# Decoder layer with state-space mixer, cross-attention and routed experts

A Trainium2 kernel in raw Bass, and a series of changes to it. Each change is traced through the code, then its result is given.

The kernel works on 32 sequences of 128 tokens in eight groups of four. A first phase applies a layer norm, input projection, causal convolution, gated scan and output projection; a second applies cross-attention and writes one row of `2 * D` values per token to `rows_dram`; a third assigns tokens to 39 expert slots, gathers each slot's rows, runs a two-layer expert and scatters the result to `out`. Each engine has its own program, and named semaphores with rising counts order every hand-over between them. The eight PSUM banks and fixed SBUF regions are reused from group to group and slot to slot, with four gather places in `slot_rows` and two output places in `o_d`.

## The inputs

The reference program's inputs, by name, type and shape:

~~~text
x: float32 [32, 128, 256]
ctx_512: float32 [32, 128, 128]
L0_attn_in_proj_w: float32 [1024, 256]
L0_attn_conv_w: float32 [512, 1, 4]
L0_attn_conv_b: float32 [512]
L0_attn_x_proj_w: float32 [32, 512]
L0_attn_dt_proj_w: float32 [512, 16]
L0_attn_dt_proj_b: float32 [512]
L0_attn_D_param: float32 [512]
L0_attn_out_proj_w: float32 [256, 512]
L0_xattn_Wq: float32 [256, 256]
L0_xattn_bq: float32 [256]
L0_xattn_Wk: float32 [128, 256]
L0_xattn_bk: float32 [256]
L0_xattn_Wv: float32 [128, 256]
L0_xattn_bv: float32 [256]
L0_ffn_centroids: float32 [8, 256]
L0_ffn_ln_g: float32 [8, 256]
L0_ffn_ln_b: float32 [8, 256]
L0_ffn_w1: float32 [8, 1024, 256]
L0_ffn_b1: float32 [8, 1024]
L0_ffn_w2: float32 [8, 256, 1024]
L0_ffn_b2: float32 [8, 256]
~~~

## The kernel

This version passes the check below. Parts that the changes do not touch are left out, as marked.

~~~python
from contextlib import ExitStack
import concourse.bass as bass
from concourse import mybir
F32 = mybir.dt.float32
F32R = mybir.dt.float32r
I32 = mybir.dt.int32
ALU = mybir.AluOpType
ACT = mybir.ActivationFunctionType
X = mybir.AxisListType.X
P = 128
EPS = 1e-5
def decoder_program(nc, x, ctx, ctx_t, in_w_t, dt_w_t, dt_b, out_w_t, wq_t, wk_t, wv, bv, lane_w,
                    w1_t, w2_t, b2, out):
    NB, T, D = x.shape
    C = ctx.shape[2]
    DI = out_w_t.shape[0]
    NS = dt_w_t.shape[0]
    E, _, F = w1_t.shape
    assert T == P and C == P and NS <= 31
    KD, KI, KF = D // P, DI // P, F // P
    GB = 4
    G = NB // GB
    GT = GB * T
    TILES = NB
    SLOTS = TILES + E - 1
    RING = 4
    SP_ = 40
    assert SLOTS <= SP_ and G == 8 and E == G and KI == GB and SLOTS % RING == 3
    rows_dram = nc.dram_tensor("token_rows", (NB * T, 2 * D), F32, kind="Internal").ap()
    with ExitStack() as stack:
        def sb(name, cols, dt=F32):
            return stack.enter_context(nc.sbuf_tensor(name, [P, cols], dt))
        def sem(name):
            return stack.enter_context(nc.semaphore(name))
        def split(ap, n):
            return ap.rearrange("p (n w) -> p n w", n=n)
        bank = [stack.enter_context(nc.psum_tensor(f"bank{i}", [P, 512], F32)) for i in range(8)]
# ... lines 38 to 45 left out
        def piece(n):
            a = cols[0]
            cols[0] += n
            return small[:, a:a + n]
# ... lines 50 to 72 left out
        L = take(lane_sb[:, :], lane_parts)
        conv_w_sb, conv_b_sb, d_sb, xpw_sb = split(L["conv_w"], KI), L["conv_b"], L["d"], split(L["xp"], KI)
        bq_sb, bk_sb, cent_sb = L["bq"], L["bk"], split(L["cent"], KD)
        WEIGHTS_AT = 98272
        class Placed:
            def __init__(self, at):
                self.at = at
            def __call__(self, name, n, dt=F32):
                t = nc.alloc_sbuf_tensor_at(name, [P, n], dt, offset=self.at)
                self.at += 4 * ((n + 7) // 8 * 8)
                return t[:, :]
# ... lines 84 to 101 left out
        alpha_all = put("alpha_all", GT)
        diag = put("diag", GT)
        outw_sb = split(put("outw", KI * D), KI)
        assert put.at <= weights_end
        B = take(arena[:, :], [("row", GB * 2 * D), ("xlT", KD * GT), ("pr", GT), ("xn", GB * D), ("xnT", KD * GT),
# ... lines 107 to 113 left out
        wq_sb, wk_sb, wqk = split(B["gT"], KD), split(B["wk"], KD), split(B["wqk"], KD)
        Dm = take(arena[:, :], [("rows", RING * 2 * D), ("xT", KD * P), ("h", F), ("hT0", F), ("hT1", F),
                                ("o", 2 * D), ("b2", E * D)])
        b2_sb = split(Dm["b2"], E)
        slot_rows = split(Dm["rows"], RING)
        xT_d = split(Dm["xT"], KD)
        hT_d = [split(Dm["hT0"], KF), split(Dm["hT1"], KF)]
        o_d = split(Dm["o"], 2)
        Cm = take(x_flat[:, :], [("lo_hot", TILES * P), ("hi_hot", TILES * SP_), ("hi_val", TILES * 2 * SP_)])
# ... lines 123 to 128 left out
        Im = take(iotas[:, :], [("e8", E), ("k128", TILES), ("lane", P), ("slot", SP_), ("tok", TILES)])
        gather_cols, scatter_cols = sb("gather_cols", RING, I32), sb("scatter_cols", 2, I32)
        gather_col = [gather_cols[:, k:k + 1] for k in range(RING)]
        scatter_col = [scatter_cols[:, k:k + 1] for k in range(2)]
        idx = sb("idx", 4 * TILES + 3 * SP_, I32)
        pos_i, hi_i, lo_i = (idx[:, k * TILES:(k + 1) * TILES] for k in range(3))
        gather_i, scatter_i, expert_i = (idx[:, 4 * TILES + k * SP_:4 * TILES + (k + 1) * SP_] for k in range(3))
        names = """ld_x0 ld_x1 ld_x ld_inw ld_lane ld_dt ld_outw ld_wb ld_ct ld_c ld_w1 ld_w2 ld_b2
            fills_set dt_zeroed ident_set consts_set neg_d_set dt_rowsum dt_rounded dt_split inw_hi_set inw_lo_set
            a_transposed a_xnT_hi a_xnT_lo a_x_done a_z_done a_first_tap a_taps a_xs a_gz
            a_xp_done a_b_hi a_b_lo a_dt_done a_abs a_exp a_ln a_twice_relu a_sp_sum a_exp_a a_exp_a1 a_alpha a_diag
            a_alpha_rows a_alpha_copied a_alpha_zeroed a_u a_scan a_y a_gated a_out_done a_resid
            b_prep b_prep_copied b_transposed b_xnT_ready b_q_done b_q_ready b_scores b_max b_top b_neg b_probs b_rcp
            b_prT_done b_prT_ready b_g_done b_gT_ready b_v_done b_xbv b_x2 b_nbias b_xhat b_xl_transposed b_xlT_ready
            b_stage_done b_stage_copied b_base b_rows_out
            c_step c_ealpha c_prefix c_slots c_map
            d_gather_col d_scatter_col d_xT_done d_xT_ready d_h_done d_h_copied d_hT_done d_hT_act d_hT_dve d_y_done d_yb
            d_o_ready d_scattered_0 d_scattered_1""".split()
        S = {n: sem(n) for n in names}
        lns = [{k: sem(f"ln{i}_{k}") for k in ("stats", "aggr", "eps", "rstd", "out")} for i in range(3)]
        gath = [sem(f"d_gathered_{i}") for i in range(RING)]
        scat = [S[f"d_scattered_{i}"] for i in range(2)]
        def ln_stats(dve, which, g):
            stats, mv, var, _ = ln_tmp[which]
            s = lns[which]
            dve.nop(nofuse=True)
            for j in range(GB):
                nc.vector.bn_stats(stats[:, j, :], x_flat[:, bass.ds(g * (GB * D) + j * D, D)]).then_inc(s["stats"], 1)
            for j in range(GB):
                dve.wait_ge(s["stats"], GB * g + j + 1)
                dve.nop(nofuse=True)
                nc.vector.bn_aggr(mv[:, j, :], stats[:, j, :]).then_inc(s["aggr"], 1)
            dve.wait_ge(s["aggr"], GB * g + GB)
            if which == 2:
                nc.vector.tensor_scalar(var[:, GB:2 * GB], mv[:, :, 1], 1 + EPS, EPS * EPS, ALU.mult, ALU.add)
            nc.vector.tensor_scalar(var[:, 0:GB], mv[:, :, 1], EPS, None, ALU.add).then_inc(s["eps"], 1)
        def ln_rstd(pool, which, g):
            _, _, var, rstd = ln_tmp[which]
            s = lns[which]
            pool.wait_ge(s["eps"], g + 1)
            nc.gpsimd.tensor_tensor(rstd, var, mhalf[:, 0:var.shape[1]], ALU.pow).then_inc(s["rstd"], 1)
        def ln_apply(dve, which, g, rstd, src, dst, done):
            mv = ln_tmp[which][1]
            for j in range(GB):
                nc.vector.tensor_scalar(dst(j), src(j), mv[:, j, 0:1], rstd[:, j:j + 1],
                                        ALU.subtract, ALU.mult).then_inc(done, 1)
        def x_tile(g, j):
            return x_flat[:, bass.ds(g * (GB * D) + j * D, D)]
        PEEL = 4
        LOOP = SLOTS // RING * RING
        block = stack.enter_context(nc.Block())
        @block.sync
        def _(sp_):
# ... lines 182 to 194 left out
            sp_.dma_start(B["wv"], wv).then_inc(S["ld_wb"], 16)
            sp_.dma_start(B["bv"], bv.rearrange("(o n) -> o n", o=1).broadcast_to([P, D])).then_inc(S["ld_wb"], 16)
            ctv = ctx_t.rearrange("b c t -> c b t")
            cv = ctx.rearrange("b t c -> t b c")
            sp_.dma_start(split(cT_sb, GB), ctv[:, 0:GB, :]).then_inc(S["ld_ct"], 16)
            sp_.dma_start(c_sb, cv[:, 0:GB, :]).then_inc(S["ld_c"], 16)
            def expert_weights(e):
                sp_.dma_start(split(w1_sb[:, bass.ds(e * (KD * F), KD * F)], KD),
                              w1_t[bass.ds(e, 1)].rearrange("o (k p) f -> p (o k) f", p=P)).then_inc(S["ld_w1"], 16)
                sp_.dma_start(split(w2_sb[:, bass.ds(e * (KF * D), KF * D)], KF),
                              w2_t[bass.ds(e, 1)].rearrange("o (k p) d -> p (o k) d", p=P)).then_inc(S["ld_w2"], 16)
            def next_ct(g):
                sp_.wait_ge(S["b_scores"], g + 1)
                sp_.dma_start(split(cT_sb, GB), ctv[:, bass.ds((g + 1) * GB, GB), :]).then_inc(S["ld_ct"], 16)
            def next_c(g):
                sp_.wait_ge(S["b_g_done"], g + 1)
                sp_.dma_start(c_sb, cv[:, bass.ds((g + 1) * GB, GB), :]).then_inc(S["ld_c"], 16)
            def rows_out(g):
                sp_.wait_ge(S["b_xhat"], GB * g + GB)
                sp_.wait_ge(S["b_base"], GB * g + GB)
                sp_.dma_start(rows_dram.rearrange("(b t) w -> t b w", t=T)[:, bass.ds(g * GB, GB), :],
                              B["row"].rearrange("p (j w) -> p j w", j=GB)).then_inc(S["b_rows_out"], 16)
# ... lines 217 to 228 left out
            sp_.wait_ge(S["b_rows_out"], 16 * G)
            sp_.dma_start(b2_sb, b2.rearrange("(o e) d -> o e d", o=1).broadcast_to([P, E, D])).then_inc(S["ld_b2"], 16)
        @block.gpsimd
        def _(pool):
            nc.gpsimd.memset(dtw_raw, 0.0).then_inc(S["dt_zeroed"], 1)
            nc.gpsimd.memset(mhalf, -0.5).then_inc(S["fills_set"], 1)
            nc.gpsimd.memset(ones[:, :], 1.0).then_inc(S["fills_set"], 1)
            nc.gpsimd.memset(b_stack.bitcast(F32), 0.0).then_inc(S["fills_set"], 1)
            pool.wait_ge(S["fills_set"], 3)
# ... lines 238 to 245 left out
            pool.wait_ge(S["fills_set"], 5)
            def gated(g, par):
                for c in range(KI):
                    pool.wait_ge(S["a_y"], KI * g + c + 1)
                    nc.gpsimd.tensor_tensor(yv[:, c, :], yv[:, c, :], gz[par][:, c, :], ALU.mult) \
                        .then_inc(S["a_gated"], 1)
            ln_rstd(pool, 0, 0)
            ln_rstd(pool, 0, 1)
            for name, base, step, per_lane in (("e8", -E, 1, 0), ("k128", 0, P, 0), ("lane", 0, 1, 0),
                                               ("slot", 0, 1, 0), ("tok", 1, P, 1)):
                nc.gpsimd.iota(Im[name], pattern=[[step, Im[name].shape[1]]], base=base, channel_multiplier=per_lane,
                               allow_small_or_imprecise_dtypes=True).then_inc(S["consts_set"], 1)
            ln_rstd(pool, 0, 2)
            gated(0, 0)
# ... lines 260 to 268 left out
            def add_bv(g):
                pool.wait_ge(lns[1]["out"], GB * g + GB)
                pool.nop(nofuse=True)
                for j in range(GB):
                    nc.gpsimd.tensor_tensor(x_tile(g, j), x_tile(g, j), B["bv"], ALU.add).then_inc(S["b_xbv"], 1)
            def base_rows(g):
                if not isinstance(g, int) or g > 0:
                    pool.wait_ge(S["b_rows_out"], 16 * g)
                for j in range(GB):
                    pool.wait_ge(lns[2]["out"], GB * g + j + 1)
                    pool.nop(nofuse=True)
                    nc.gpsimd.tensor_tensor(row[:, j, 1, :], x_tile(g, j), xlB[:, j, :], ALU.add) \
                        .then_inc(S["b_base"], 1)
            def rstd_b(g):
                pool.wait_ge(lns[1]["out"], GB * g)
                ln_rstd(pool, 1, g)
            rstd_b(1)
            pool.wait_ge(S["ld_wb"], 16 * 4)
            add_bv(0)
            rstd_b(2)
            def step_b(i, has_next, has_stats):
                if has_stats:
                    rstd_b(i + 3)
                if has_next:
                    add_bv(i + 1)
                ln_rstd(pool, 2, i)
                base_rows(i)
            step_b(0, True, True)
            with pool.Fori(1, G - 3) as i:
                step_b(i, True, True)
            step_b(G - 3, True, False)
            step_b(G - 2, True, False)
            step_b(G - 1, False, False)
            def gather(s, k):
                nc.gpsimd.tensor_copy(gather_col[k], gather_i[:, bass.ds(s, 1)]).then_inc(S["d_gather_col"], 1)
                pool.wait_ge(S["d_gather_col"], s + 1)
                pool.nop(nofuse=True)
                nc.gpsimd.indirect_dma_start(
                    out=slot_rows[:, k, :], out_offset=None, in_=rows_dram,
                    in_offset=bass.IndirectOffsetOnAxis(ap=gather_col[k], axis=0)).then_inc(gath[k], 16)
            def scatter(s, k):
                pool.wait_ge(S["d_o_ready"], s + 1)
                pool.nop(nofuse=True)
                nc.gpsimd.tensor_copy(scatter_col[k], scatter_i[:, bass.ds(s, 1)]).then_inc(S["d_scatter_col"], 1)
                pool.wait_ge(S["d_scatter_col"], s + 1)
                pool.nop(nofuse=True)
                nc.gpsimd.indirect_dma_start(
                    out=out.rearrange("b t d -> (b t) d"), in_=o_d[:, k, :], in_offset=None,
                    out_offset=bass.IndirectOffsetOnAxis(ap=scatter_col[k], axis=0),
                    bounds_check=NB * T - 1, oob_is_err=False).then_inc(scat[k], 16)
            pool.wait_ge(S["b_rows_out"], 16 * G)
            pool.wait_ge(S["b_stage_copied"], G + 3)
            pool.wait_ge(S["c_map"], 1)
            for s in range(RING):
                gather(s, s)
            pool.wait_ge(S["c_map"], 2)
            def serve(s, k, more=True):
                scatter(s, k % 2)
                if more:
                    gather(s + RING, k)
            with pool.Fori(0, LOOP // RING - 1) as it:
                for k in range(RING):
                    serve(RING * it + k, k)
            for s in range(LOOP - RING, SLOTS):
                serve(s, s % RING, s + RING < SLOTS)
            pool.wait_ge(scat[0], 16 * ((SLOTS + 1) // 2))
            pool.wait_ge(scat[1], 16 * (SLOTS // 2))
        @block.tensor
        def _(pe):
            matmul = nc.tensor.matmul
            def transpose_xn(g):
                pe.wait_ge(lns[0]["out"], GB * g + GB)
                for k in range(KD):
                    if not isinstance(g, int) or g > 0:
                        pe.wait_ge(S["a_gz"], KI * (g - 1) + k + 1)
                    for j in range(GB):
                        mm = nc.tensor.transpose(bank[k][:, j * P:(j + 1) * P], xnA[:, j, k * P:(k + 1) * P], ident[:, :])
                    mm.then_inc(S["a_transposed"], 1)
            def in_proj(g, c, first_col, to, done):
# ... lines 348 to 355 left out
            def x_part(g):
                for c in range(KI):
                    if not isinstance(g, int) or g > 0:
                        pe.wait_ge(S["a_abs"], GB * (g - 1) + c + 1)
                    in_proj(g, c, 0, bank[2 + c][:, :], S["a_x_done"])
            def z_part(g, resid_before=True):
                for c in range(KI):
                    if c >= 2:
# ... lines 364 to 366 left out
                    in_proj(g, c, DI, bank[c][:, :], S["a_z_done"])
            def x_proj(g, par):
                for c in range(KI):
                    pe.wait_ge(S["a_xs"], KI * g + c + 1)
                    mm = matmul(bank[6][0:NS, :], xpw_sb[:, c, :], xs[par][:, c, :], start=(c == 0), stop=(c == KI - 1))
                mm.then_inc(S["a_xp_done"], 1)
            def dt_proj(g):
                pe.wait_ge(S["a_b_hi"], 2 * g + 2)
                pe.wait_ge(S["a_b_lo"], g + 1)
                for j in range(GB):
                    if j < 2:
                        pe.wait_ge(S["a_gz"], KI * g + j + 3)
                    tokens = b_stack[:, j * P:(j + 1) * P]
                    matmul(bank[2 + j][:, :], tokens, dtw_stack[:, 0:DI], start=True, stop=True).then_inc(S["a_dt_done"], 1)
                for j in range(GB):
                    mm = matmul(bank[6][:, 2 * j:2 * j + 2], b_stack[:, j * P:(j + 1) * P], dtw_stack[:, DI:DI + 2],
                                start=True, stop=True)
                mm.then_inc(S["a_dt_done"], 1)
            def alpha_rows(g):
                for j in range(GB):
                    pe.wait_ge(S["a_diag"], GB * g + j + 1)
                    mm = matmul(bank[7][:, j * P:(j + 1) * P], ones[:, :], diag[:, j * P:(j + 1) * P],
                                start=True, stop=True)
                mm.then_inc(S["a_alpha_rows"], 1)
            def out_proj(g):
                pe.wait_ge(S["a_gated"], KI * g + KI)
                for j in range(GB):
                    for c in range(KI):
                        mm = matmul(bank[j // 2][:, (j % 2) * D:(j % 2) * D + D],
                                    yv[:, c, j * P:(j + 1) * P], outw_sb[:, c, :], start=(c == 0), stop=(c == KI - 1))
                    mm.then_inc(S["a_out_done"], 1)
            def step_a(g, par, has_prev=True, has_next=True):
                x_proj(g, par)
                if has_next:
                    transpose_xn(g + 1)
                dt_proj(g)
                if has_next:
                    x_part(g + 1)
                if has_prev:
                    out_proj(g - 1)
# ... lines 407 to 441 left out
            def transpose_b(src, done):
                for k in range(KD):
                    for j in range(GB):
                        mm = nc.tensor.transpose(bank[k][:, j * P:(j + 1) * P], src[:, j, k * P:(k + 1) * P], ident[:, :])
                    mm.then_inc(done, 1)
            def xn_t(n):
                pe.wait_ge(lns[1]["out"], GB * n + GB)
                transpose_b(xnB, S["b_transposed"])
            def xl_t(n, n_xn):
                pe.wait_ge(lns[2]["out"], GB * n + GB)
                pe.wait_ge(S["b_xnT_ready"], KD * n_xn)
                transpose_b(xlB, S["b_xl_transposed"])
            def q_part(n):
                pe.wait_ge(S["b_xnT_ready"], KD * n + KD)
                for k in range(KD):
                    mm = matmul(bank[4][:, :], wqk[:, k, :], xnTB[:, k, :], start=(k == 0), stop=(k == KD - 1))
                mm.then_inc(S["b_q_done"], 1)
# ... lines 459 to 465 left out
            def probs_t(i):
                pe.wait_ge(S["b_probs"], GB * i + GB)
                for j in range(GB):
                    mm = nc.tensor.transpose(bank[6][:, j * P:(j + 1) * P], pr[:, j, :], ident[:, :])
                mm.then_inc(S["b_prT_done"], 1)
# ... lines 471 to 478 left out
            def v_part(i):
                pe.wait_ge(S["b_gT_ready"], i + 1)
                for j in range(GB):
                    if j % 2 == 0 and (not isinstance(i, int) or i > 0):
                        pe.wait_ge(S["b_x2"], GB * (i - 1) + j + 2)
                    matmul(bank[2 + j // 2][:, (j % 2) * D:(j % 2) * D + D], B["gT"][:, j * P:(j + 1) * P],
                           B["wv"], start=True, stop=True).then_inc(S["b_v_done"], 1)
            def stage(n, with_shift=True, with_aff=True):
                if with_shift:
                    pe.wait_ge(S["b_xnT_ready"], KD * n + KD)
# ... lines 489 to 510 left out
            stage(1, with_aff=False)
            def step_b(i, has_prev=True, has_next=True, has_stage=True, has_xn=True):
                probs_t(i)
                if has_next:
                    scores(i + 1)
                if has_xn:
                    xn_t(i + 2)
                g_part(i, i + 2)
                if has_prev:
                    xl_t(i - 1, i + 3 if has_xn else G)
                v_part(i)
                if has_stage:
                    stage(i + 2, with_shift=has_xn, with_aff=has_prev)
                if has_xn:
                    q_part(i + 2)
            step_b(0, has_prev=False)
            with pe.Fori(1, G - 3) as i:
                step_b(i)
            step_b(G - 3)
            step_b(G - 2, has_xn=False)
            step_b(G - 1, has_next=False, has_xn=False)
            pe.wait_ge(S["b_xlT_ready"], KD * (G - 1))
            xl_t(G - 1, G)
            pe.wait_ge(S["b_stage_copied"], G + 2)
            stage(G + 2, with_shift=False)
            pe.wait_ge(S["c_step"], 5)
            matmul(bank[0][:, 0:TILES * E], before[:, :], Rm["hot"], start=True, stop=True)
            matmul(bank[1][:, 0:TILES * E], ones[:, :], Rm["hot"], start=True, stop=True).then_inc(S["c_prefix"], 1)
            for j in range(TILES):
                pe.wait_ge(S["c_slots"], j // GB + 1)
                mm = matmul(bank[2][:, 0:2 * SP_], split(Cm["lo_hot"], TILES)[:, j, :],
                            split(Cm["hi_val"], TILES)[:, j, :], start=(j == 0), stop=(j == TILES - 1))
            mm.then_inc(S["c_prefix"], 1)
            def xT(s, k, turn):
                pe.wait_ge(gath[k], 16 * turn + 16)
                if not isinstance(s, int) or s > 0:
                    pe.wait_ge(S["d_xT_ready"], KD * s)
                for d in range(KD):
                    mm = nc.tensor.transpose(bank[0][:, d * P:(d + 1) * P], slot_rows[:, k, d * P:(d + 1) * P], ident[:, :])
                mm.then_inc(S["d_xT_done"], 1)
            def hidden(s):
                e = pe.value_load(expert_i[0:1, bass.ds(s, 1)], min_val=0, max_val=E - 1)
                pe.wait_ge(S["d_xT_ready"], KD * s + KD)
                for half in range(2):
                    if not isinstance(s, int) or s > 0:
                        pe.wait_ge(S["d_h_copied"], 2 * (s - 1) + half + 1)
                    for k in range(KD):
                        mm = matmul(bank[2 + half][:, :], xT_d[:, k, :],
                                    w1_sb[:, bass.ds(e * (KD * F) + k * F + half * 512, 512)],
                                    start=(k == 0), stop=(k == KD - 1))
                    mm.then_inc(S["d_h_done"], 1)
            def hidden_t(s):
                for half in range(2):
                    pe.wait_ge(S["d_h_copied"], 2 * s + half + 1)
                    if not isinstance(s, int) or s > 0:
                        pe.wait_ge(S["d_hT_act"] if half == 0 else S["d_hT_dve"], 4 * s)
                    for f in range(4):
                        kf = 4 * half + f
                        mm = nc.tensor.transpose(bank[4 + half][:, f * P:(f + 1) * P], Dm["h"][:, kf * P:(kf + 1) * P], ident[:, :])
                    mm.then_inc(S["d_hT_done"], 1)
            def y_part(s, par):
                e = pe.value_load(expert_i[0:1, bass.ds(s, 1)], min_val=0, max_val=E - 1)
                if not isinstance(s, int) or s > 0:
                    pe.wait_ge(S["d_yb"], s)
                for f in range(KF):
                    pe.wait_ge(S["d_hT_act"] if f < 4 else S["d_hT_dve"], 4 * s + f % 4 + 1)
                    mm = matmul(bank[6][:, 0:D], hT_d[par][:, f, :], w2_sb[:, bass.ds(e * (KF * D) + f * D, D)],
                                start=(f == 0), stop=(f == KF - 1))
                mm.then_inc(S["d_y_done"], 1)
            def slot(s, k, turn, ahead=3):
                if ahead > 1:
                    hidden(s + 2)
                if ahead > 0:
                    hidden_t(s + 1)
                if ahead > 2:
                    xT(s + 3, (k + 3) % RING, turn)
                y_part(s, k % 2)
            pe.wait_ge(S["c_map"], 2)
            pe.wait_ge(S["ld_w1"], 16 * E)
            pe.wait_ge(S["ld_w2"], 16 * E)
            xT(0, 0, 0)
            hidden(0)
            xT(1, 1, 0)
            hidden(1)
            hidden_t(0)
            xT(2, 2, 0)
            for s in range(PEEL):
                slot(s, s, (s + 3) // RING)
            with pe.Fori(0, (LOOP - PEEL - RING) // RING) as it:
                for k in range(RING):
                    slot(RING * it + k + PEEL, k, it + 1 + (k + 3) // RING)
            for s in range(LOOP - RING, SLOTS):
                slot(s, s % RING, (s + 3) // RING, ahead=min(3, SLOTS - 1 - s))
        @block.scalar
        def _(act):
            act_ = nc.scalar.activation
            act.dma_start(inw_raw, in_w_t.rearrange("(k p) n -> p k n", p=P)).then_inc(S["ld_inw"], 16)
            def copy_xnT(g):
                for k in range(KD):
                    act.wait_ge(S["a_transposed"], KD * g + k + 1)
                    act_(xnT_hi[:, k, :], bank[k][:, :], ACT.Copy).then_inc(S["a_xnT_hi"], 1)
            def first_tap(g):
                for c in range(KI):
                    act.wait_ge(S["a_x_done"], KI * g + c + 1)
                    act_(xc[:, c, :], bank[2 + c][:, :], ACT.Identity, bias=conv_b_sb[:, c:c + 1],
                         scale=conv_w_sb[:, c, 3:4]).then_inc(S["a_first_tap"], 1)
            def silu_x(g, par):
                for c in range(KI):
                    act.wait_ge(S["a_taps"], 3 * KI * g + 2 * KI + c + 1)
                    act_(xs[par][:, c, :], xc[:, c, :], ACT.Silu).then_inc(S["a_xs"], 1)
            def silu_z(g, par):
                for c in range(KI):
                    act.wait_ge(S["a_z_done"], KI * g + c + 1)
                    act_(gz[par][:, c, :], bank[c][:, :], ACT.Silu).then_inc(S["a_gz"], 1)
            def copy_b(g):
                act.wait_ge(S["a_xp_done"], g + 1)
                act_(b_stack[0:NS, :], bank[6][0:NS, :], ACT.Copy).then_inc(S["a_b_hi"], 1)
                act.wait_ge(S["a_b_hi"], 2 * g + 1)
                act_(b_stack[64:64 + NS, :], b_stack[0:NS, :], ACT.Copy).then_inc(S["a_b_hi"], 1)
# ... lines 630 to 636 left out
            def softplus_ln(g):
                for j in range(GB):
                    act.wait_ge(S["a_exp"], GB * g + j + 1)
                    act_(sp[:, j, :], sp[:, j, :], ACT.Ln, bias=1.0, accum_out=ln_sum[:, j:j + 1]).then_inc(S["a_ln"], 1)
            def exp_alpha(g):
                act.wait_ge(S["a_sp_sum"], g + 1)
                act_(exp_a, sp_sum, ACT.Exp, scale=-1.0 / DI).then_inc(S["a_exp_a"], 1)
            def copy_alpha(g):
                act.wait_ge(S["a_alpha_rows"], g + 1)
                act_(alpha_all, bank[7][:, :], ACT.Copy).then_inc(S["a_alpha_copied"], 1)
# ... lines 647 to 653 left out
            act.wait_ge(S["fills_set"], 5)
            def step_a(g, par, has_next=True):
                copy_b(g)
                if has_next:
# ... lines 658 to 681 left out
            def copy_xn_t(n):
                for k in range(KD):
                    act.wait_ge(S["b_transposed"], KD * n + k + 1)
                    act_(xnTB[:, k, :], bank[k][:, :], ACT.Copy).then_inc(S["b_xnT_ready"], 1)
            def copy_xl_t(n):
                for k in range(KD):
                    act.wait_ge(S["b_xl_transposed"], KD * n + k + 1)
                    act_(xlTB[:, k, :], bank[k][:, :], ACT.Copy).then_inc(S["b_xlT_ready"], 1)
            def copy_q(n):
                act.wait_ge(S["b_q_done"], n + 1)
                act_(B["q"], bank[4][:, :], ACT.Identity, bias=q_bias).then_inc(S["b_q_ready"], 1)
# ... lines 693 to 697 left out
            def copy_prT(i):
                act.wait_ge(S["b_prT_done"], i + 1)
                act_(B["prT"], bank[6][:, :], ACT.Copy).then_inc(S["b_prT_ready"], 1)
            def copy_gT(i):
                act.wait_ge(S["b_g_done"], i + 1)
                act_(B["gT"], bank[7][:, :], ACT.Copy).then_inc(S["b_gT_ready"], 1)
# ... lines 704 to 716 left out
            normalise(2)
            def step_b(i, has_prev=True, has_next=True, has_xn=True, has_stats=True):
                copy_prT(i)
                if has_xn:
                    copy_xn_t(i + 2)
                copy_gT(i)
                if has_next:
                    exp_scores(i + 1)
                if has_prev:
                    copy_xl_t(i - 1)
                if has_stats:
                    normalise(i + 3)
                if has_xn:
                    copy_q(i + 2)
# ... lines 731 to 739 left out
            def copy_h(s):
                for half in range(2):
                    if not isinstance(s, int) or s > 0:
                        act.wait_ge(S["d_hT_done"], 2 * (s - 1) + half + 1)
                    act.wait_ge(S["d_h_done"], 2 * s + half + 1)
                    act_(Dm["h"][:, half * 512:(half + 1) * 512], bank[2 + half][:, :], ACT.Copy).then_inc(S["d_h_copied"], 1)
            def relu_lo(s, par):
                e = act.value_load(expert_i[0:1, bass.ds(s, 1)], min_val=0, max_val=E - 1)
                act.wait_ge(S["d_hT_done"], 2 * s + 1)
# ... lines 749 to 770 left out
        def _(dve):
            v = nc.vector
            stt = nc.vector.scalar_tensor_tensor
            def ln_out(g):
                dve.wait_ge(lns[0]["rstd"], g + 1)
                ln_apply(dve, 0, g, ln_tmp[0][3], lambda j: x_tile(g, j), lambda j: xnA[:, j, :], lns[0]["out"])
            def xnT_rest(g):
                for k in range(KD):
                    dve.wait_ge(S["a_xnT_hi"], KD * g + k + 1)
                    v.tensor_tensor(xnT_lo[:, k, :], bank[k][:, :], xnT_hi[:, k, :], ALU.subtract) \
                        .then_inc(S["a_xnT_lo"], 1)
            def b_rest(g):
                dve.wait_ge(S["a_b_hi"], 2 * g + 1)
                v.tensor_tensor(b_stack[32:32 + NS, :], bank[6][0:NS, :], b_stack[0:NS, :], ALU.subtract) \
                    .then_inc(S["a_b_lo"], 1)
            def conv(g, tap):
                for c in range(KI):
                    if tap == 1:
                        dve.wait_ge(S["a_first_tap"], KI * g + c + 1)
                    else:
                        dve.wait_ge(S["a_taps"], 3 * KI * g + KI * (tap - 2) + c + 1)
                    late = split(xc[:, c, :], GB)[:, :, tap:T]
                    stt(late, split(bank[2 + c][:, :], GB)[:, :, 0:T - tap], conv_w_sb[:, c, 3 - tap:4 - tap], late,
                        ALU.mult, ALU.add).then_inc(S["a_taps"], 1)
            def alphas(g):
                dve.wait_ge(S["a_dt_done"], (GB + 1) * g + GB + 1)
                dve.wait_ge(S["a_ln"], GB * g + GB)
                v.tensor_tensor(twice_relu, abs_sum, bank[6][:, 0:2 * GB:2], ALU.add).then_inc(S["a_twice_relu"], 1)
                dve.wait_ge(S["a_twice_relu"], g + 1)
                stt(sp_sum, twice_relu, 0.5, ln_sum, ALU.mult, ALU.add).then_inc(S["a_sp_sum"], 1)
                dve.wait_ge(S["a_exp_a"], g + 1)
                v.tensor_scalar(exp_a1, exp_a, 1.0, None, ALU.add).then_inc(S["a_exp_a1"], 1)
                dve.wait_ge(S["a_exp_a1"], g + 1)
                v.reciprocal(alpha, exp_a1).then_inc(S["a_alpha"], 1)
                dve.wait_ge(S["a_alpha"], g + 1)
                for j in range(GB):
                    v.tensor_scalar(diag[:, j * P:(j + 1) * P], ident[:, :], alpha[:, j:j + 1], None,
                                    ALU.mult).then_inc(S["a_diag"], 1)
            def scan_chunk(g, c):
                dve.wait_ge(S["a_u"], KI * g + c + 1)
                v.tensor_tensor_scan(uu[:, c, :], alpha_all, uu[:, c, :], 0.0, ALU.mult, ALU.add).then_inc(S["a_scan"], 1)
            def y_chunk(g, par, c):
                dve.wait_ge(S["a_scan"], KI * g + c + 1)
                stt(yv[:, c, :], uu[:, c, :], neg_d[:, c:c + 1], xs[par][:, c, :], ALU.mult, ALU.add) \
                    .then_inc(S["a_y"], 1)
            def recurrence(g, par):
                dve.wait_ge(S["a_alpha_copied"], g + 1)
                v.memset(split(alpha_all, GB)[:, :, 0:1], 0.0).then_inc(S["a_alpha_zeroed"], 1)
                for c in range(KI):
                    stt(uu[:, c, :], bank[7][:, :], 1.0, xs[par][:, c, :], ALU.subtract, ALU.mult).then_inc(S["a_u"], 1)
                dve.wait_ge(S["a_alpha_zeroed"], g + 1)
                scan_chunk(g, 0)
                scan_chunk(g, 1)
                y_chunk(g, par, 0)
                scan_chunk(g, 2)
                y_chunk(g, par, 1)
                scan_chunk(g, 3)
            def resid(g):
                for half in range(2):
                    dve.wait_ge(S["a_out_done"], GB * g + 2 * half + 2)
                    dst = x_flat[:, bass.ds(g * (GB * D) + half * 2 * D, 2 * D)]
                    v.tensor_tensor(dst, bank[half][:, :], dst, ALU.add).then_inc(S["a_resid"], 1)
            dve.wait_ge(S["ld_x0"], 16)
            ln_stats(dve, 0, 0)
            ln_out(0)
            dve.wait_ge(S["inw_hi_set"], 1)
            v.tensor_tensor(inw_lo, inw_raw, inw_hi, ALU.subtract).then_inc(S["inw_lo_set"], 1)
# ... lines 838 to 840 left out
            dve.wait_ge(S["ld_lane"], 16)
            v.tensor_scalar(neg_d, d_sb, -1.0, None, ALU.mult).then_inc(S["neg_d_set"], 1)
            conv(0, 1)
            conv(0, 2)
            ln_out(1)
            conv(0, 3)
            dve.wait_ge(S["ld_dt"], 16 * 6)
# ... lines 848 to 850 left out
            dve.wait_ge(S["dt_rowsum"], 2)
            v.tensor_copy(dtw_round, dtw_raw).then_inc(S["dt_rounded"], 1)
            dve.wait_ge(S["dt_rounded"], 1)
            v.tensor_copy(dtw_stack[0:64, :], dtw_raw[0:64, :])
            v.tensor_tensor(dtw_stack[64:P, :], dtw_raw[64:P, :], dtw_round[64:P, :], ALU.subtract) \
                .then_inc(S["dt_split"], 1)
            dve.wait_ge(S["ld_x"], 16)
            dve.wait_ge(S["ident_set"], 2)
            dve.wait_ge(S["neg_d_set"], 1)
            def step_a(g, par, has_prev=True, has_next=True, stats=0):
                b_rest(g)
                if has_prev:
                    y_chunk(g - 1, 1 - par, 2)
                    y_chunk(g - 1, 1 - par, 3)
                if has_next:
                    xnT_rest(g + 1)
                if stats is not None:
                    ln_stats(dve, stats, g + 2 if stats == 0 else 0)
                if has_next:
                    conv(g + 1, 1)
                    conv(g + 1, 2)
                if stats == 0:
                    ln_out(g + 2)
                alphas(g)
                if has_prev:
                    resid(g - 1)
                if has_next:
                    conv(g + 1, 3)
                recurrence(g, par)
            step_a(0, 0, has_prev=False)
            with dve.Fori(0, (G - 4) // 2) as it:
                for k in range(2):
                    step_a(2 * it + k + 1, (k + 1) % 2)
            step_a(G - 3, 1)
            step_a(G - 2, 0, stats=None)
            dve.wait_ge(S["a_resid"], 2)
            step_a(G - 1, 1, has_next=False, stats=1)
            y_chunk(G - 1, 1, 2)
            y_chunk(G - 1, 1, 3)
            def scale_and_bias(n):
                dve.wait_ge(lns[1]["rstd"], n + 1)
                stt(att_nbias, ln_tmp[1][1][:, :, 0], -1.0, ln_tmp[1][3], ALU.mult, ALU.mult).then_inc(S["b_nbias"], 1)
            def sums_rcp(i):
                dve.wait_ge(S["b_probs"], GB * i + GB)
                v.reciprocal(att_rcp, att_sum).then_inc(S["b_rcp"], 1)
# ... lines 896 to 903 left out
            def add_attn(i):
                dve.wait_ge(S["b_rcp"], i + 1)
                dve.wait_ge(S["b_xbv"], GB * i + GB)
                for j in range(GB):
                    dve.wait_ge(S["b_v_done"], GB * i + 2 * (j // 2) + 2)
                    stt(x_tile(i, j), bank[2 + j // 2][:, (j % 2) * D:(j % 2) * D + D], att_rcp[:, j:j + 1],
                        x_tile(i, j), ALU.mult, ALU.add).then_inc(S["b_x2"], 1)
            def copy_stage(n, with_shift=True, with_aff=True):
                dve.wait_ge(S["b_stage_done"], n + 1)
                if with_shift:
                    if not isinstance(n, int) or n > 0:
                        dve.wait_ge(S["b_neg"], n)
                    ins = v.tensor_scalar(shift, bank[7][:, GB * E:GB * E + GB], bq_bk, None, ALU.add)
                if with_aff:
                    ins = v.tensor_copy(affs[:, bass.ds((n - 3) * GB, GB), :], split(bank[7][:, 0:GB * E], GB))
                ins.then_inc(S["b_stage_copied"], 1)
            def normalised_twice(i):
                rstd = ln_tmp[2][3]
                if not isinstance(i, int) or i > 0:
                    dve.wait_ge(S["b_xl_transposed"], KD * i)
                    dve.wait_ge(S["b_base"], GB * i)
# ... lines 925 to 939 left out
            scale_and_bias(2)
            def step_b(i, has_prev=True, has_next=True, has_stage=True, has_xn=True, has_stats=True):
                sums_rcp(i)
                if has_next:
                    score_max(i + 1)
                if has_stats:
                    ln_stats(dve, 1, i + 3)
                add_attn(i)
                if has_stats:
                    scale_and_bias(i + 3)
                dve.wait_ge(S["b_x2"], GB * i + GB)
                ln_stats(dve, 2, i)
                if has_stage:
                    copy_stage(i + 2, with_shift=has_xn, with_aff=has_prev)
                normalised_twice(i)
# ... lines 955 to 962 left out
            def step(ins):
                ins.then_inc(S["c_step"], 1)
                steps[0] += 1
                dve.wait_ge(S["c_step"], steps[0])
            hot, tot = split(Rm["hot"], TILES), split(Rm["tot"], TILES)
            def over_e(ap):
                return ap.rearrange("p (t o) -> p t o", o=1).broadcast_to([P, TILES, E])
            def over_t(ap, n=TILES):
                return ap.rearrange("p (o e) -> p o e", o=1).broadcast_to([P, n, ap.shape[1]])
# ... lines 972 to 1007 left out
            def wide(ap, n):
                m = ap.shape[1]
                return ap.rearrange("p (t o) -> p t o", o=1).broadcast_to([P, m, n])
# ... lines 1011 to 1033 left out
            def load_e(s):
                return dve.value_load(expert_i[0:1, bass.ds(s, 1)], min_val=0, max_val=E - 1)
            lng_f, lnb_f, b1_f = L["ln_g"], L["ln_b"], L["b1"]
            def affine(s):
                e = load_e(s)
                dve.wait_ge(S["d_xT_done"], s + 1)
                if not isinstance(s, int) or s > 0:
                    dve.wait_ge(S["d_h_done"], 2 * s)
                for k in range(KD):
                    v.tensor_scalar(xT_d[:, k, :], bank[0][:, k * P:(k + 1) * P], lng_f[:, bass.ds(e + k * E, 1)],
                                    lnb_f[:, bass.ds(e + k * E, 1)], ALU.mult, ALU.add).then_inc(S["d_xT_ready"], 1)
            def relu_hi(s, par):
                e = load_e(s)
                dve.wait_ge(S["d_hT_done"], 2 * s + 2)
                if not isinstance(s, int) or s > 1:
                    dve.wait_ge(S["d_y_done"], s - 1)
                for f in range(4, 8):
                    v.tensor_scalar(hT_d[par][:, f, :], bank[5][:, (f - 4) * P:(f - 3) * P],
                                    b1_f[:, bass.ds(e * KF + f, 1)], 0.0, ALU.add, ALU.max).then_inc(S["d_hT_dve"], 1)
            def finish(s, place, k, turn):
                e = load_e(s)
                dve.wait_ge(S["d_y_done"], s + 1)
                if not isinstance(s, int) or s > 1:
                    dve.wait_ge(scat[k], 16 * turn)
                v.tensor_tensor(o_d[:, k, :], bank[6][:, 0:D], Dm["b2"][:, bass.ds(e * D, D)], ALU.add).then_inc(S["d_yb"], 1)
                dve.wait_ge(S["d_yb"], s + 1)
                stt(o_d[:, k, :], o_d[:, k, :], slot_alpha[:, bass.ds(s, 1)], slot_rows[:, place, D:2 * D],
                    ALU.mult, ALU.add).then_inc(S["d_o_ready"], 1)
            def slot(s, k, turn, ahead=3):
                if ahead > 0:
                    relu_hi(s + 1, (k + 1) % 2)
# ... lines 1065 to 1081 left out
def kernel(**inputs):
    import numpy as np
    import concourse.bacc as bacc
    from concourse.bass_utils import run_bass_kernel_spmd
    def t(name, axes=None):
        a = np.asarray(inputs[name])
        return np.ascontiguousarray(a if axes is None else np.transpose(a, axes))
    def lanes(a):
        return a.reshape(a.shape[0] // P, P, -1).transpose(1, 0, 2).reshape(P, -1)
# ... lines 1091 to 1107 left out
    for name, a in arrays:
        feeds[f"in_{name}"] = a
        args.append(nc.dram_tensor(f"in_{name}", a.shape, mybir.dt.from_np(a.dtype), kind="ExternalInput").ap())
    shape = inputs["x"].shape
    args.append(nc.dram_tensor("layer_out", shape, F32, kind="ExternalOutput").ap())
# ... lines 1113 to 1116 left out
~~~

## The check

Each version is built for the chip and then run in the instruction-level simulator with its race detector on. The run must end, and the outputs must be finite and agree with the reference within bounds. A version can fail by a data race (a PSUM bank conflict among them), a semaphore race, a deadlock, NaN or inf, wrong values, a read of memory that it has not written, or a refusal by the build. The simulator fills memory that was never written with NaN and refuses most reads of bytes that still belong to an earlier tile.

## Change 1, to the kernel above

~~~diff
--- before.py
+++ after.py
@@ -299,8 +299,13 @@
             step_b(G - 3, True, False)
             step_b(G - 2, True, False)
             step_b(G - 1, False, False)
-            def gather(s, k):
+            def gather(s, k, after=None):
+                if after is not None:
+                    pool.wait_ge(S["d_xT_done"], after + 1)
+                    pool.nop(nofuse=True)
                 nc.gpsimd.tensor_copy(gather_col[k], gather_i[:, bass.ds(s, 1)]).then_inc(S["d_gather_col"], 1)
+                if after is not None:
+                    pool.wait_ge(S["d_o_ready"], after + 1)
                 pool.wait_ge(S["d_gather_col"], s + 1)
                 pool.nop(nofuse=True)
                 nc.gpsimd.indirect_dma_start(
@@ -323,9 +328,9 @@
                 gather(s, s)
             pool.wait_ge(S["c_map"], 2)
             def serve(s, k, more=True):
+                if more:
+                    gather(s + RING, k, after=s)
                 scatter(s, k % 2)
-                if more:
-                    gather(s + RING, k)
             with pool.Fori(0, LOOP // RING - 1) as it:
                 for k in range(RING):
                     serve(RING * it + k, k)
@@ -383,9 +388,9 @@
                                 start=True, stop=True)
                 mm.then_inc(S["a_dt_done"], 1)
             def alpha_rows(g):
-                for j in range(GB):
-                    pe.wait_ge(S["a_diag"], GB * g + j + 1)
-                    mm = matmul(bank[7][:, j * P:(j + 1) * P], ones[:, :], diag[:, j * P:(j + 1) * P],
+                pe.wait_ge(S["a_alpha"], g + 1)
+                for j in range(GB):
+                    mm = matmul(bank[7][:, j * P:(j + 1) * P], alpha[:, j:j + 1].broadcast_to([P, P]), ident[:, :],
                                 start=True, stop=True)
                 mm.then_inc(S["a_alpha_rows"], 1)
             def out_proj(g):
@@ -543,8 +548,6 @@
             mm.then_inc(S["c_prefix"], 1)
             def xT(s, k, turn):
                 pe.wait_ge(gath[k], 16 * turn + 16)
-                if not isinstance(s, int) or s > 0:
-                    pe.wait_ge(S["d_xT_ready"], KD * s)
                 for d in range(KD):
                     mm = nc.tensor.transpose(bank[0][:, d * P:(d + 1) * P], slot_rows[:, k, d * P:(d + 1) * P], ident[:, :])
                 mm.then_inc(S["d_xT_done"], 1)
~~~

The change issues the next gather ahead of the scatter behind two new waits, feeds `alpha_rows` from a broadcast of `alpha`, and drops the `d_xT_ready` wait from `xT`. Two things are to be checked: whether `xT` overwrites `bank[0]` only after `affine` has read the previous slot, and whether `alpha_rows` leaves the same values in `bank[7]` from an `alpha` that is complete.

`xT(s)` writes `bank[0]`, and `affine(s - 1)` reads it, adding `KD` = 2 to `d_xT_ready`. The removed wait asked for `KD * s`. `hidden(s - 1)` waits for `KD * (s - 1) + KD`, the same number, and always stands earlier on the Tensor engine: `hidden(0)` before `xT(1)`, `hidden(1)` before `xT(2)`, and in `slot` `hidden(s + 2)` before `xT(s + 3)`. The overwrite therefore stays behind the read.

The stationary operand now holds `alpha[k]` in every column and the moving one is `ident`, so element (m, n) is the sum over k of `alpha[k] * ident[k, n]`, which is `alpha[n]`, as with `ones` and `diag`. `a_alpha` rises once per group, on the `reciprocal`, so `g + 1` means a complete `alpha`. Before the next `reciprocal`, `recurrence(g)` waits for `a_alpha_copied`, which follows `a_alpha_rows`. Its scans wait for all four `a_u`, so the readers of `bank[7]` are finished too.

For the early gather, `d_xT_done` at `after + 1` proves that gather `after` has landed, and `d_o_ready` frees its `slot_rows` place.

Verdict: it passes the check.

Result: the version passed the check.

## Change 2, on top of change 1

~~~diff
--- before.py
+++ after.py
@@ -388,9 +388,9 @@
                                 start=True, stop=True)
                 mm.then_inc(S["a_dt_done"], 1)
             def alpha_rows(g):
-                pe.wait_ge(S["a_alpha"], g + 1)
-                for j in range(GB):
-                    mm = matmul(bank[7][:, j * P:(j + 1) * P], alpha[:, j:j + 1].broadcast_to([P, P]), ident[:, :],
+                for j in range(GB):
+                    pe.wait_ge(S["a_diag"], GB * g + j + 1)
+                    mm = matmul(bank[7][:, j * P:(j + 1) * P], ones[:, :], diag[:, j * P:(j + 1) * P],
                                 start=True, stop=True)
                 mm.then_inc(S["a_alpha_rows"], 1)
             def out_proj(g):
@@ -548,6 +548,8 @@
             mm.then_inc(S["c_prefix"], 1)
             def xT(s, k, turn):
                 pe.wait_ge(gath[k], 16 * turn + 16)
+                if not isinstance(s, int) or s > 0:
+                    pe.wait_ge(S["d_xT_ready"], KD * s)
                 for d in range(KD):
                     mm = nc.tensor.transpose(bank[0][:, d * P:(d + 1) * P], slot_rows[:, k, d * P:(d + 1) * P], ident[:, :])
                 mm.then_inc(S["d_xT_done"], 1)
@@ -571,11 +573,13 @@
                         kf = 4 * half + f
                         mm = nc.tensor.transpose(bank[4 + half][:, f * P:(f + 1) * P], Dm["h"][:, kf * P:(kf + 1) * P], ident[:, :])
                     mm.then_inc(S["d_hT_done"], 1)
-            def y_part(s, par):
+            def y_part(s, par, between=lambda: None):
                 e = pe.value_load(expert_i[0:1, bass.ds(s, 1)], min_val=0, max_val=E - 1)
                 if not isinstance(s, int) or s > 0:
                     pe.wait_ge(S["d_yb"], s)
                 for f in range(KF):
+                    if f == KF // 2:
+                        between()
                     pe.wait_ge(S["d_hT_act"] if f < 4 else S["d_hT_dve"], 4 * s + f % 4 + 1)
                     mm = matmul(bank[6][:, 0:D], hT_d[par][:, f, :], w2_sb[:, bass.ds(e * (KF * D) + f * D, D)],
                                 start=(f == 0), stop=(f == KF - 1))
@@ -586,8 +590,9 @@
                 if ahead > 0:
                     hidden_t(s + 1)
                 if ahead > 2:
-                    xT(s + 3, (k + 3) % RING, turn)
-                y_part(s, k % 2)
+                    y_part(s, k % 2, lambda: xT(s + 3, (k + 3) % RING, turn))
+                else:
+                    y_part(s, k % 2)
             pe.wait_ge(S["c_map"], 2)
             pe.wait_ge(S["ld_w1"], 16 * E)
             pe.wait_ge(S["ld_w2"], 16 * E)
@@ -869,11 +874,11 @@
                     xnT_rest(g + 1)
                 if stats is not None:
                     ln_stats(dve, stats, g + 2 if stats == 0 else 0)
+                if stats == 0:
+                    ln_out(g + 2)
                 if has_next:
                     conv(g + 1, 1)
                     conv(g + 1, 2)
-                if stats == 0:
-                    ln_out(g + 2)
                 alphas(g)
                 if has_prev:
                     resid(g - 1)
~~~

The change restores the `diag` form of `alpha_rows` and the `d_xT_ready` wait in `xT`, places `xT` midway through `y_part`, and moves `ln_out(g + 2)` ahead of two `conv` calls. Two things are to be checked: whether the partial sum in `bank[6]` survives the transposes issued inside its group, and whether `ln_out` writes `xnA` only after `transpose_xn(g + 1)` has read it.

`y_part(s)` issues eight matmuls into `bank[6][:, 0:D]`, with `start` only at `f == 0`. At `f == 4` it calls `xT(s + 3)`, whose two transposes write `bank[0]`. Each bank tensor is 512 fp32 wide, 2 KiB. The Trainium skill's page "PSUM — Partial Sum Buffer" states that a clearing write clears the written-bits of its own 2 KiB bank only. The bits of `bank[6]` stay set, and matmuls 4 to 7 add to the partial sum. The inner waits close no circle: `hidden(s + 2)` has already met the `d_xT_ready` count, and gather `s + 3` needs only slot `s - 1` finished, or is one of the first four.

In the Vector engine's `step_a`, `xnT_rest(g + 1)` precedes `ln_out(g + 2)`. It waits for `a_xnT_hi` up to `KD * (g + 2)`; `copy_xnT(g + 1)` posts the last of those counts only after both `a_transposed` increments of `transpose_xn(g + 1)`. The reads of `xnA` are therefore finished before it is overwritten. The wait inside `ln_out` is for `rstd`, which needs the `eps` of the preceding `ln_stats` and neither of the two `conv` calls.

Verdict: it passes the check.

Result: the version passed the check.

## Change 3, on top of change 2

~~~diff
--- before.py
+++ after.py
@@ -300,9 +300,6 @@
             step_b(G - 2, True, False)
             step_b(G - 1, False, False)
             def gather(s, k, after=None):
-                if after is not None:
-                    pool.wait_ge(S["d_xT_done"], after + 1)
-                    pool.nop(nofuse=True)
                 nc.gpsimd.tensor_copy(gather_col[k], gather_i[:, bass.ds(s, 1)]).then_inc(S["d_gather_col"], 1)
                 if after is not None:
                     pool.wait_ge(S["d_o_ready"], after + 1)
@@ -879,6 +876,8 @@
                 if has_next:
                     conv(g + 1, 1)
                     conv(g + 1, 2)
+                if stats == 0:
+                    ln_out(g + 2)
                 alphas(g)
                 if has_prev:
                     resid(g - 1)
~~~

The change removes the `d_xT_done` wait and its nop from the start of `gather`, and adds an `ln_out(g + 2)` call after the `conv` calls in `step_a`. Two things are to be checked: whether the counts of `lns[0]["out"]` still tell `transpose_xn` that `xnA` is final, and whether `gather_col[k]` is rewritten only after the gather that reads it has finished.

`step_a` now calls `ln_out(g + 2)` twice where `stats == 0`, so each such step adds 8 to `lns[0]["out"]`. After `ln_out(0)`, `ln_out(1)` and step 0 the count is 16, which already satisfies `transpose_xn(3)`. The count alone no longer proves that `xnA` is final. `x_proj(g)`, ahead of `transpose_xn(g + 1)`, still does: it needs `a_xs`, which follows `conv(g, 3)`, and that stands behind both calls of `ln_out(g + 1)` on the Vector queue, a strict FIFO in the Trainium skill's "PSUM — Partial Sum Buffer". The second call writes the same values and stands behind the `a_taps` waits of `conv(g + 1, 2)`, which cover the first call's writes, so this place holds.

`gather(0, 0)` issues an indirect DMA that takes its offsets from `gather_col[0]` and adds 16 to `gath[0]` when it completes. After gathers 1 to 3 and a `c_map` wait, `serve(0, 0)` calls `gather(4, 0, after=0)`. Its first instruction is the `tensor_copy` into `gather_col[0]`; the `d_o_ready` wait comes after it.

GpSimd has by then waited on neither `gath[0]` nor anything that follows from it, so the rewrite may meet a gather still reading its offsets. From `s = 1` on, the `d_o_ready` wait of `scatter(s - 1)` covers the copy; the first one is a data race.

Verdict: it fails with a data race.

Result: the version failed with a data race.

~~~text
RaceCondition: Single-core race (core 0)
WRITE(gather_cols) without proper synchronization with prior op READ(gather_cols) that updates d_gathered_0 to 16, but this WRITE only waited on d_gathered_0 >= 0.
Prior Instruction I-483 :  PL DMACopy out=[dt.float32@arena_set:[[10240, 128], [1, 512]]] in=[dt.float32@token_rows_set:[[512, 4096], [1, 512]], dt.int32@gather_cols_set:[[4, 128], [1, 1]], R[Pool_last_index_481]] queue=qPoolDynamic mode=Copy oob_is_err=True cce_op=AluOpType.bypass single_packet=False ant_dge_precooked=False  update:S[d_gathered_0]+=16
Current Instruction I-508 :  PL TensorCopy out=[dt.int32@gather_cols_set:[[4, 128], [1, 1]]] in=[dt.int32@idx_set:R[Pool_tmp_515][[248, 128], [1, 1]]]  update:S[d_gather_col]++1
~~~
